# A change to a kernel

A Trainium2 kernel in Tile for eight cores. Each change is traced through the code before it is run; then its result is given, and at the end why.

## The inputs

From the reference program:

~~~python
kernel_name = 'mk_seq_postln_d1_jaxref_r4_3b8f8a'
~~~

The reference program's inputs, by name, type and shape, before any split over the cores:

~~~text
L0_attn_hidden_states: bfloat16 [8, 512, 512]
L0_attn_in_proj_w: bfloat16 [2048, 512]
L0_attn_conv_w: bfloat16 [1024, 4]
L0_attn_conv_b: bfloat16 [1024]
L0_attn_x_proj_w: bfloat16 [64, 1024]
L0_attn_dt_proj_w: bfloat16 [1024, 32]
L0_attn_dt_proj_b: bfloat16 [1024]
L0_attn_A_log: bfloat16 [1024, 16]
L0_attn_D: bfloat16 [1024]
L0_attn_out_proj_w: bfloat16 [512, 1024]
L0_ffn_gate_w: bfloat16 [8, 512]
L0_ffn_expert_w: bfloat16 [8, 512, 512]
L0_ffn_expert_b: bfloat16 [8, 512]
~~~

## The kernel

This version passes the check below. Parts that the changes do not touch are left out, as marked.

~~~python
from concourse import mybir
import concourse.bass as bass
F32 = mybir.dt.float32
BF = mybir.dt.bfloat16
FH = mybir.dt.float16
AF = mybir.ActivationFunctionType
ALU = mybir.AluOpType
AX = ("core_a", "core_b", "hbm")
T = 128
NCH = 4
M = 8
NS = 16
NG = NCH * M * 4
NPE = 8
def input_shard_spec():
    return {
        "L0_attn_hidden_states": (AX, None, None),
        "L0_ffn_expert_w": (AX, None, None),
        "L0_attn_out_proj_w": (None, AX),
    }
def kernel(tc, ins, outs):
    nc = tc.nc
    PS = bass.MemoryType.PSUM
    g = {k.split("_", 2)[2] if k.startswith("L0_attn") or k.startswith("L0_ffn") else k: v for k, v in ins.items()}
    hid, w_in, conv_w, conv_b = g["hidden_states"], g["in_proj_w"], g["conv_w"], g["conv_b"]
    w_x, w_dt, b_dt, A_log, D_, w_o = g["x_proj_w"], g["dt_proj_w"], g["dt_proj_b"], g["A_log"], g["D"], g["out_proj_w"]
    gate_w, ew, eb = g["gate_w"], g["expert_w"], g["expert_b"]
    out = outs[0]
    groups = [list(range(8))]
    from contextlib import ExitStack
    with ExitStack() as st:
        pool = lambda name, bufs, **k: st.enter_context(tc.tile_pool(name=name, bufs=bufs, **k))
        cst = pool("cst", 1)
        stg = pool("stg", 2)
        wk = pool("wk", 2)
        wk1 = pool("wk1", 1)
        wk3 = pool("wk3", 3)
        dr = pool("dr", 2, space=bass.MemoryType.DRAM)
        pA = pool("pA", 1, space=PS)
        pB = pool("pB", 2, space=PS)
        pY = pool("pY", 1, space=PS)
        pM = pool("pM", 4, space=PS)
        st.enter_context(tc.manual_schedule(engines=None))
        x_sb = cst.tile([128, NCH, 512], BF, name="x_sb")
        ident = cst.tile([128, 128], BF, name="ident")
        identh = cst.tile([128, 128], FH, name="identh")
        ones = cst.tile([128, T], BF, name="ones")
        cw16 = cst.tile([128, M, 5], BF, name="cw16")
        cw = cst.tile([128, M, 5], F32, name="cw")
        smallw = wk3.tile([128, 2048], BF, name="h")
        xpn = smallw[:, 0:1024]
        dtn = smallw[:, 1024:2048].rearrange("p (m k) -> p m k", m=M)
        al = cst.tile([128, M, NS], BF, name="al")
        A32 = cst.tile([128, M, NS], F32, name="A32")
        D16 = cst.tile([128, M], BF, name="D16")
        gwn = wk3.tile([128, 512], BF, name="te")
        ebp = cst.tile([128, 512], BF, name="ebp")
        bias1 = cst.tile([128, 1], F32, name="bias1")
        g16 = cst.tile([128, 128], BF, name="g16")
        wT = cst.tile([128, 4, 2048], BF, name="wT")
        wall = cst.tile([128, 8, 5, 512], BF, name="wall")
        Dw = cst.tile([128, M, 5, 128], BF, name="Dw")
        DA = cst.tile([128, M, NPE, 128], BF, name="DA")
        DD = cst.tile([128, M, 128], BF, name="DD")
        xpT = cst.tile([128, M, 128], BF, name="xpT")
        dtT = cst.tile([128, 1024], BF, name="dtT")
        gwT = cst.tile([128, 4, 128], BF, name="gwT")
        hl = cst.tile([128, M, NS], BF, name="hl")
        NDA = 8
        dAb = [cst.tile([128, 4, T], F32, name=f"dA{i}") for i in range(NDA)]
        py4 = pY.tile([128, 4, T], F32, name="py4")
        wxs = stg.tile([128, 8, 512], BF, name="stg")
        wzs = stg.tile([128, 8, 512], BF, name="stg")
        nc.sync.dma_start(out=x_sb[:, 0, :], in_=hid[0, 0:128, :])
        def ld_wx(i):
            nc.sync.dma_start(out=wxs[:, 2 * i:2 * i + 2, :], in_=w_in[256 * i:256 * i + 256, :].rearrange("(m p) k -> p m k", p=128))
# ... lines 77 to 103 left out
        def pmt(dt=F32, shape=(4, 128)):
            if wide[0]:
                alt[0] = (alt[0] + 1) % 7
                p, nm = [(pM, "pm"), (pB, "pb"), (pM, "pm"), (pA, "pa"), (pM, "pm"), (pB, "pb"), (pM, "pm")][alt[0]]
                return p.tile([128, *shape], dt, name=nm)
            return pM.tile([128, *shape], dt, name="pm")
        wide = [True]
        def acopy(d, s):
            nc.scalar.copy(d, s)
        def vcopy(d, s):
            nc.vector.tensor_copy(d, s)
        def transpose4(dst, srcs, ev, dt=BF):
            p = pmt(dt)
            for j, s in enumerate(srcs):
                nc.tensor.transpose(p[:, j, :], s, (ident if dt == BF else identh)[:])
            ev(dst, p[:])
        def load_exp_ln(sid=6):
            nc.scalar.add_instruction(mybir.InstLoadActFuncSet(name=nc.get_next_instruction_name(), act_func_set_id=sid, engine=mybir.EngineType.Activation))
        def prep_w(half, m, ev):
            src = wzs if half else wxs
            mm = half * 8 + m
            transpose4(wT[:, :, mm * 128:(mm + 1) * 128], [src[:, m, kt * 128:(kt + 1) * 128] for kt in range(4)], ev)
        def prep_Dw(hf):
            for m, k in [(m, k) for m in range(hf * 4, hf * 4 + 4) for k in range(4)] + [(m, 4) for m in range(hf * 4, hf * 4 + 4)]:
                if True:
                    nc.vector.tensor_scalar(out=Dw[:, m, k, :], in0=ident[:], scalar1=cw[:, m, k:k + 1], scalar2=None, op0=ALU.mult)
        def prep_Dw_p(hf):
            sl = slice(hf * 4, hf * 4 + 4)
            nc.gpsimd.tensor_tensor(out=Dw[:, sl], in0=ident[:].unsqueeze(1).unsqueeze(1).to_broadcast([128, 4, 5, 128]),
                                    in1=cw16[:, sl].unsqueeze(3).to_broadcast([128, 4, 5, 128]), op=ALU.mult)
        def prep_xpT(hf, ev):
            transpose4(xpT[:, hf * 4:hf * 4 + 4, :], [xpn[:, (hf * 4 + j) * 128:(hf * 4 + j + 1) * 128] for j in range(4)], ev)
        def prep_dtT(hf, ev):
            transpose4(dtT[:, hf * 512:(hf + 1) * 512].rearrange("p (j d) -> p j d", j=4), [dtn[:, hf * 4 + j, :] for j in range(4)], ev)
        def prep_DA_v(m):
            for i in range(NPE):
                n = i + 4 * (i // 4)
                nc.vector.tensor_scalar(out=DA[:, m, i, :], in0=ident[:], scalar1=A32[:, m, n:n + 1], scalar2=None, op0=ALU.mult)
        def prep_DA_p(m):
            for i in range(2):
                nc.gpsimd.tensor_tensor(out=DA[:, m, 4 * i:4 * i + 4, :], in0=ident[:].unsqueeze(1).to_broadcast([128, 4, 128]),
                                        in1=A32[:, m, 8 * i:8 * i + 4].unsqueeze(2).to_broadcast([128, 4, 128]), op=ALU.mult)
        def prep_DD():
            nc.gpsimd.tensor_tensor(out=DD[:], in0=ident[:].unsqueeze(1).to_broadcast([128, M, 128]),
                                    in1=D16[:].unsqueeze(2).to_broadcast([128, M, 128]), op=ALU.mult)
        own = {}
        def own_load():
            own["n"] = stg.tile([128, 8, 512], BF, name="stg")
            nc.sync.dma_start(out=own["n"][:, 0:4, :], in_=ew[0].rearrange("(a p) k -> p a k", p=128))
            nc.sync.dma_start(out=own["n"][:, 4, :].rearrange("p (a k) -> p a k", a=4), in_=w_o[:, :].rearrange("(a p) k -> p a k", p=128))
            nc.sync.dma_start(out=ebp[0:8, :], in_=eb[:, :])
            own["t"] = stg.tile([128, 8, 512], BF, name="stg")
        def own_T(i):
            n, t = own["n"], own["t"]
            if i < 4:
                srcs = [n[:, a, i * 128:(i + 1) * 128] for a in range(4)]
            else:
                srcs = [n[:, 4, a * 128:(a + 1) * 128] for a in range(4)]
            transpose4(t[:, i, :].rearrange("p (a o) -> p a o", a=4), srcs, vcopy)
        def own_send():
            with tc.collective(replica_groups=groups, shared_outs=[wall[:]], sems=1) as cc:
                (recv,) = cc.sems
                inc = cc.remote_dma_broadcast_einops(wall[:], own["t"][:, 0:5, :], remote_sem=recv, repeat="R p a f -> S p R a f")
                cc.wait_inc(recv, inc, acquire=[wall[:]])
        def prep_gate():
            transpose4(gwT[:], [gwn[:, kt * 128:(kt + 1) * 128] for kt in range(4)], acopy)
        S = [dict() for _ in range(NCH)]
        def pro_xT(c):
            s = S[c]
            s["xT"] = wk.tile([128, 4, T], BF, name="xT")
            transpose4(s["xT"][:], [x_sb[:, c, kt * 128:(kt + 1) * 128] for kt in range(4)], acopy)
            s["xin"] = wk.tile([128, M, 3 + T], FH, name="xin")
            if c == 0:
                nc.gpsimd.memset(s["xin"][:, :, 0:3], 0.0)
            else:
                nc.gpsimd.tensor_copy(s["xin"][:, :, 0:3], S[c - 1]["xin"][:, :, T:T + 3])
        def mm_w(c, p, j, m):
            for kt in range(4):
                nc.tensor.matmul(p[:, j, :], wT[:, kt, m * 128:(m + 1) * 128], S[c]["xT"][:, kt, :], start=(kt == 0), stop=(kt == 3))
        def pro_in(c, i, ev=acopy):
            s = S[c]
            if i % 2 == 0:
                s["pin"] = pmt()
            p = s["pin"]
            for j in (2 * (i % 2), 2 * (i % 2) + 1):
                mm_w(c, p, j, (i // 2) * 4 + j)
            if i % 2:
                hf = i // 2
                ev(s["xin"][:, hf * 4:hf * 4 + 4, 3:3 + T], p[:])
        def pro_conv(c, i):
            s = S[c]
            if i % 2 == 0:
                s["pc", i // 2] = pmt()
            p = s["pc", i // 2]
            for j in (2 * (i % 2), 2 * (i % 2) + 1):
                m = (i // 2) * 4 + j
                for k in range(4):
                    nc.tensor.matmul(p[:, j, :], Dw[:, m, k, :], s["xin"][:, m, k:k + T], start=(k == 0), stop=False)
                nc.tensor.matmul(p[:, j, :], Dw[:, m, 4, :], ones[:], start=False, stop=True)
        def pro_z(c, i):
            s = S[c]
            if i % 2 == 0:
                s["pz", i // 2] = pmt()
            for j in (2 * (i % 2), 2 * (i % 2) + 1):
                mm_w(c, s["pz", i // 2], j, 8 + (i // 2) * 4 + j)
            if i == 0:
                s["sz"] = wk.tile([128, M, T], FH, name="sz")
            if i % 2:
                hf = i // 2
                acopy(s["sz"][:, hf * 4:hf * 4 + 4, :], s["pz", hf][:])
        def silu_x(c, hf):
            s = S[c]
            if hf == 0:
                s["xc"] = wk.tile([128, M, T], FH, name="xc")
            nc.scalar.activation(s["xc"][:, hf * 4:hf * 4 + 4, :], s["pc", hf][:], AF.Silu)
        def silu_z(c):
            sz = S[c]["sz"]
            nc.scalar.activation(sz[:], sz[:], AF.Silu)
        def pro_silu(c):
            silu_x(c, 0)
            silu_x(c, 1)
            silu_z(c)
            load_exp_ln()
        def pro_xp(c):
            s = S[c]
            xc = s["xc"]
            p = pmt(F32, (512,))
            for m in range(M):
                nc.tensor.matmul(p[:, 0:T], xpT[:, m, :], xc[:, m, :], start=(m == 0), stop=(m == M - 1))
            for m in range(M):
                nc.tensor.matmul(p[:, T:T + NS], xc[:, m, :], xpT[:, m, 96:112], start=(m == 0), stop=(m == M - 1))
            s["dtC"] = wk.tile([128, T], BF, name="dtC")
            s["BT"] = wk.tile([128, NS], F32, name="BT")
            if c == 0:
                nc.vector.tensor_scalar(out=s["dtC"][:], in0=p[:, 0:T], scalar1=bias1[:], scalar2=None, op0=ALU.add)
                nc.vector.tensor_copy(s["BT"][:], p[:, T:T + NS])
            else:
                nc.scalar.activation(s["dtC"][:], p[:, 0:T], AF.Identity, bias=bias1[:])
                nc.scalar.copy(s["BT"][:], p[:, T:T + NS])
            cd = dr.tile([NS, T], BF, name="cd")
            nc.sync.dma_start(out=cd[:], in_=s["dtC"][64:80, :])
            s["Cb"] = wk.tile([128, NS, T], BF, name="Cb")
            nc.sync.dma_start(out=s["Cb"][:], in_=cd[:].partition_broadcast(128))
        def pro_Bd(c, q):
            s = S[c]
            if q == 0:
                s["Bd"] = wk.tile([128, NS, T], BF, name="Bd")
            if c == 0:
                for n in range(4 * q, 4 * q + 4):
                    nc.vector.tensor_scalar(out=s["Bd"][:, n, :], in0=ident[:], scalar1=s["BT"][:, n:n + 1], scalar2=None, op0=ALU.mult)
            else:
                nc.gpsimd.tensor_tensor(out=s["Bd"][:, 4 * q:4 * q + 4, :], in0=ident[:].unsqueeze(1).to_broadcast([128, 4, 128]),
                                        in1=s["BT"][:, 4 * q:4 * q + 4].unsqueeze(2).to_broadcast([128, 4, 128]), op=ALU.mult)
        def pro_dt(c, hf):
            s = S[c]
            if hf == 0:
                s["dl"] = wk.tile([128, M, T], BF, name="dl")
            p = pmt()
            for j in range(4):
                m = hf * 4 + j
                nc.tensor.matmul(p[:, j, :], dtT[:, m * 128:(m + 1) * 128], s["dtC"][:], start=True, stop=True)
            a = wk.tile([128, 4, T], F32, name="spa")
            nc.scalar.activation(a[:], p[:], AF.Abs)
            nc.scalar.activation(a[:], a[:], AF.Exp, scale=-1.0)
            nc.scalar.activation(a[:], a[:], AF.Ln, bias=1.0)
            s["spp", hf] = (p, a)
        def pro_sp(c, hf):
            s = S[c]
            p, a = s["spp", hf]
            sl = slice(hf * 4, hf * 4 + 4)
            nc.vector.scalar_tensor_tensor(out=s["dl"][:, sl, :], in0=p[:], scalar=0.0, in1=a[:], op0=ALU.max, op1=ALU.add)
            u = wk.tile([128, 4, T], BF, name="u")
            nc.vector.tensor_tensor(out=u[:], in0=s["dl"][:, sl, :], in1=s["xc"][:, sl, :], op=ALU.mult)
            s["u", hf] = u
        def pro_u(c, hf):
            s = S[c]
            if hf == 0:
                s["uT"] = wk.tile([128, 1024], BF, name="uT")
            transpose4(s["uT"][:, hf * 512:(hf + 1) * 512].rearrange("p (j d) -> p j d", j=4), [s["u", hf][:, j, :] for j in range(4)], acopy)
        def pro_da0(c):
            s = S[c]
            e = wk1.tile([128, M, NS], F32, name="e0")
            nc.gpsimd.tensor_tensor(out=e[:], in0=A32[:], in1=s["dl"][:, :, 0:1].to_broadcast([128, M, NS]), op=ALU.mult)
            s["da0"] = wk1.tile([128, M, NS], F32, name="da0")
            nc.scalar.activation(s["da0"][:], e[:], AF.Exp)
        gt = {}
        def on_pe(G):
            return G % 2 == 0
        def g_pa(G):
            c, m, q = G // 32, (G // 4) % 8, G % 4
            s = S[c]
            pa = pA.tile([128, 4, T], F32, name="pa")
            for j in range(4):
                nc.tensor.matmul(pa[:, j, :], DA[:, m, 2 * q + j, :], s["dl"][:, m, :], start=True, stop=True)
            s["pa", m, q] = pa
        def g_exp(G):
            c, m, q = G // 32, (G // 4) % 8, G % 4
            dA = dAb[G % NDA]
            if on_pe(G):
                nc.scalar.activation(dA[:, :, 1:], S[c]["pa", m, q][:, :, 1:], AF.Exp)
            else:
                for j in range(4):
                    n = 4 * q + j
                    nc.scalar.activation(dA[:, j, 1:], S[c]["dl"][:, m, 1:], AF.Exp, scale=A32[:, m, n:n + 1])
        def g_pb(G):
            c, m, q = G // 32, (G // 4) % 8, G % 4
            s = S[c]
            pb = pB.tile([128, 4, T], F32, name="pb")
            nc.tensor.matmul(pb[:].rearrange("p a t -> p (a t)"), s["uT"][:, m * 128:(m + 1) * 128],
                             s["Bd"][:, 4 * q:4 * q + 4, :].rearrange("p a t -> p (a t)"), start=True, stop=(c == 0))
            if c > 0:
                nc.tensor.matmul(pb[:, :, 0], ident[:], gt[c, m][:, 4 * q:4 * q + 4], start=False, stop=True)
            s["pb", m, q] = pb
        def g_gt(c, m):
            if 0 < c < NCH:
                gt[c, m] = wk3.tile([128, NS], BF, name="gt")
                nc.gpsimd.tensor_tensor(out=gt[c, m][:], in0=S[c]["da0"][:, m, :], in1=hl[:, m, :], op=ALU.mult)
        def g_scan(G):
            c, m, q = G // 32, (G // 4) % 8, G % 4
            s = S[c]
            if q == 0:
                s["h", m] = wk3.tile([128, NS, T], BF, name="h")
            nc.vector.tensor_tensor_scan(s["h", m][:, 4 * q:4 * q + 4, :].rearrange("p a t -> p (a t)"),
                                         dAb[G % NDA][:].rearrange("p a t -> p (a t)"), s["pb", m, q][:].rearrange("p a t -> p (a t)"),
                                         0.0, ALU.mult, ALU.add)
        def g_prod(G):
            c, m, q = G // 32, (G // 4) % 8, G % 4
            s = S[c]
            h = s["h", m]
            pr = wk3.tile([128, 8, T], BF, name="pr")
            k = 4 * (q - 1)
            eng = nc.vector if G == NG - 1 else nc.gpsimd
            eng.tensor_tensor(out=pr[:], in0=h[:, k:k + 8, :], in1=s["Cb"][:, k:k + 8, :], op=ALU.mult)
            s["pr", m, q] = pr
            if q == 3 and c + 1 < NCH:
                nc.gpsimd.tensor_copy(hl[:, m, :], h[:, :, T - 1])
        def g_py(G, half):
            c, m, q = G // 32, (G // 4) % 8, G % 4
            s = S[c]
            py = py4[:, m % 4, :]
            if q == 1 and half == 0:
                nc.tensor.matmul(py, DD[:, m, :], s["xc"][:, m, :], start=True, stop=False)
            for j in range(4 * half, 4 * half + 4):
                nc.tensor.matmul(py, ident[:], s["pr", m, q][:, j, :], start=False, stop=(q == 3 and j == 7))
        def g_gate(c, m):
            s = S[c]
            if m == 0:
                s["yg"] = wk.tile([128, M, T], BF, name="yg")
            nc.vector.tensor_tensor(out=s["yg"][:, m, :], in0=py4[:, m % 4, :], in1=s["sz"][:, m, :], op=ALU.mult)
        def ln_stats(src, eps=1e-5):
            st6 = wk1.tile([128, 6], F32, name="st6")
            mv = wk1.tile([128, 2], F32, name="mv")
            rs = wk.tile([128, 2], F32, name="rs")
            ve = wk.tile([128, 2], F32, name="ve")
# ... lines 358 to 365 left out
        def ln_apply(dst, src, rs):
            nc.scalar.activation(dst, src, AF.Identity, bias=rs[:, 1:2], scale=rs[:, 0:1])
        def epi_out(c, i):
            s = S[c]
            if i == 0:
                s["po"] = pmt(F32, (512,))
                nc.tensor.matmul(s["po"][:], ident[:], x_sb[:, c, :], start=True, stop=False)
            for m in ((0, 1), (2, 3, 4), (5, 6, 7))[i]:
                nc.tensor.matmul(s["po"][:], s["yg"][:, m, :], wall[:, m, 4, :], start=False, stop=(m == M - 1))
        def epi_ln1(c):
            s = S[c]
            s["rs1"] = ln_stats(s["po"][:])
            s["x1"] = wk1.tile([128, 512], FH, name="x1")
            ln_apply(s["x1"][:], s["po"][:], s["rs1"])
        def epi_x1T(c):
            s = S[c]
            s["x1T"] = wk1.tile([128, 4, T], FH, name="x1T")
            transpose4(s["x1T"][:], [s["x1"][:, kt * 128:(kt + 1) * 128] for kt in range(4)], acopy, FH)
        def epi_gate1(c):
            s = S[c]
            p = pmt(F32, (512,))
            for kt in range(4):
                nc.tensor.matmul(p[:, 0:8], s["x1T"][:, kt, :], gwT[:, kt, 0:8], start=(kt == 0), stop=(kt == 3))
            s["plg"] = p
        def epi_gate1b(c):
            s = S[c]
            p = s["plg"]
            lg = wk1.tile([128, 8], F32, name="lg")
            nc.vector.tensor_copy(lg[:], p[:, 0:8])
            t8 = wk1.tile([128, 8], F32, name="t8")
            nc.vector.max(t8[:], lg[:])
            nm = wk1.tile([128, 1], F32, name="nm")
            nc.vector.tensor_scalar(out=nm[:], in0=t8[:, 0:1], scalar1=-1.0, scalar2=None, op0=ALU.mult)
            e8 = wk1.tile([128, 8], F32, name="e8")
            nc.scalar.activation(e8[:], lg[:], AF.Exp, bias=nm[:])
            s["gate"] = (lg, t8, e8)
        def epi_gate2(c):
            s = S[c]
            lg, t8, e8 = s["gate"]
            ge = wk.tile([128, 8], F32, name="ge")
            sm = wk1.tile([128, 1], F32, name="sm")
            nc.vector.scalar_tensor_tensor(out=ge[:], in0=lg[:], scalar=t8[:, 1:2], in1=e8[:], op0=ALU.is_ge, op1=ALU.mult, accum_out=sm[:])
            nc.vector.reciprocal(sm[:], sm[:])
            nc.vector.tensor_scalar(out=ge[:], in0=ge[:], scalar1=sm[:], scalar2=None, op0=ALU.mult)
            s["ge"] = ge
            nc.vector.tensor_copy(g16[:, 0:8], ge[:])
        def epi_gate3(c):
            s = S[c]
            pt = pmt(BF)
            nc.tensor.transpose(pt[:, 0, :], g16[:], ident[:])
            s["gT"] = wk1.tile([128, 128], BF, name="gT")
            nc.scalar.copy(s["gT"][:], pt[:, 0, :])
        def epi_moe_mm(c, e):
            s = S[c]
            p = pmt(F32, (512,))
            for kt in range(4):
                nc.tensor.matmul(p[:], s["x1T"][:, kt, :], wall[:, e, kt, :], start=(kt == 0), stop=(kt == 3))
            s["pe", e] = p
        def epi_moe_ev(c, e):
            s = S[c]
            if e in DVE_E:
                if e == 1:
                    s["acc"] = wk1.tile([128, 512], FH, name="acc")
                nc.vector.scalar_tensor_tensor(out=s["acc"][:], in0=s["pe", e][:], scalar=s["ge"][:, e:e + 1],
                                               in1=(s["x1"] if e == 1 else s["acc"])[:], op0=ALU.mult, op1=ALU.add)
            else:
                te = wk3.tile([128, 512], BF, name="te")
                nc.scalar.activation(te[:], s["pe", e][:], AF.Copy, scale=s["ge"][:, e:e + 1])
                s["te", e] = te
        def epi_moe_pf(c, alone=False):
            s = S[c]
            s["pf"] = pmt(F32, (512,))
            nc.tensor.matmul(s["pf"][:], s["gT"][:], ebp[:], start=True, stop=alone)
        def epi_moe_acc(c, e):
            s = S[c]
            if e == 7:
                nc.tensor.matmul(s["pf"][:], identh[:], s["acc"][:], start=False, stop=True)
            elif e not in DVE_E:
                nc.tensor.matmul(s["pf"][:], ident[:], s["te", e][:], start=False, stop=False)
        def epi_fin(c):
            s = S[c]
            rs = ln_stats(s["pf"][:])
            s["res"] = wk1.tile([128, 512], BF, name="res")
            ln_apply(s["res"][:], s["pf"][:], rs)
        def epi_send(c):
            s = S[c]
            ev = stg.tile([128, 8, 512], BF, name="stg")
            with tc.collective(replica_groups=groups, shared_outs=[ev[:]], sems=1) as cc:
                (recv,) = cc.sems
                inc = cc.remote_dma_broadcast_einops(ev[:], s["res"][:], remote_sem=recv, repeat="R p f -> S p R f")
                cc.wait_inc(recv, inc, acquire=[ev[:]])
            s["ev"] = ev
        def epi_store(c):
            nc.sync.dma_start(out=out[:, c * 128:(c + 1) * 128, :].rearrange("r p f -> p r f"), in_=S[c]["ev"][:])
        def U(cost, gap, f, *a, act=0.0, ps=0, need=0):
            def run():
                f(*a)
            run.nm = getattr(f, '__name__', '') + str(a)
            run.act, run.ps, run.need = act, ps, max(need, ps)
            return (cost, gap, run)
        EPACE = [0.0, 13000.0, 13000.0]
        def two(i):
            return dict(ps=1 if i % 2 == 0 else -1, act=0.43 if i % 2 else 0.0)
        def pro_phase1(c):
            L = [U(264, 0, pro_xT, c, act=0.43, need=1)]
            L += [U(528, 2 if i == 0 else 0, pro_in, c, i, **two(i)) for i in range(4)]
            L += [U(528, 0, pro_z, c, i, **two(i)) for i in range(4)]
            L += [U(660, 0, pro_conv, c, i, ps=1 - i % 2) for i in range(4)]
            return L
        def pro_phase2(c):
            A = [U(1100, 2, pro_xp, c, act=0.3, need=1), U(264, 2, pro_dt, c, 0, act=1.4, ps=1), U(264, 0, pro_dt, c, 1, act=1.4, ps=1),
                 U(0, 3, pro_sp, c, 0, ps=-1), U(0, 0, pro_sp, c, 1, ps=-1), U(0, 0, pro_da0, c, act=0.2)]
            B = [U(0, 0, pro_Bd, c, 0), U(264, 1, pro_u, c, 0, act=0.43, need=1), U(0, 0, pro_Bd, c, 1), U(264, 0, pro_u, c, 1, act=0.43, need=1),
                 U(0, 0, pro_Bd, c, 2), U(0, 0, pro_Bd, c, 3)]
            return A, B
        def weave(A, B):
            out_ = []
            na, nb = len(A), len(B)
            ib = 0
            for ia, a in enumerate(A):
                out_.append(a)
                while ib * na < (ia + 1) * nb and ib < nb:
                    out_.append(B[ib])
                    ib += 1
            return out_ + B[ib:]
        def epi_units(c):
            def ev(e):
                return U(0, 1, epi_moe_ev, c, e, act=0.0 if e in DVE_E else 0.52, ps=-1)
            def mm(e):
                return U(1060, 0, epi_moe_mm, c, e, ps=1)
            L = [U(800, 0, epi_out, c, 0, ps=1), U(800, 0, epi_out, c, 1), U(800, 0, epi_out, c, 2), U(0, 1, epi_ln1, c, act=0.95, ps=-1),
                 U(264, 3, epi_x1T, c, act=0.43, need=1), U(100, 2, epi_gate1, c, ps=1), mm(0),
                 U(0, 2, epi_gate1b, c, act=0.2, ps=-1), mm(1), U(0, 1, epi_gate2, c), U(60, 1, epi_gate3, c, act=0.15, need=1), U(264, 1, epi_moe_pf, c, ps=1)]
            for e in range(8):
                L.append(ev(e))
                if e + 2 < 8:
                    L.append(mm(e + 2))
                if e > 0 and (e - 1) not in DVE_E:
                    L.append(U(264, 0, epi_moe_acc, c, e - 1))
            L += [U(264, 1, epi_moe_acc, c, 7), U(0, 1, epi_fin, c, act=0.95, ps=-1), U(0, 2, epi_send, c), U(0, 5, epi_store, c)]
            return L
        def pro_list(c):
            L = []
            P1 = pro_phase1(c + 1) if c + 1 < NCH else []
            if c == 0:
                pw = [U(264, 0, prep_w, 1, m, vcopy, need=1) for m in range(8)]
                L += [U(264, 0, pro_dt, 0, 1, act=1.4, ps=1), P1.pop(0)] + pw[0:3] + [U(0, 1, pro_sp, 0, 1, ps=-1), U(264, 1, pro_u, 0, 1, act=0.43, need=1)]
                L += pw[3:]
                L += [U(528, 1 if i == 0 else 0, pro_z, 0, i, **two(i)) for i in range(4)] + P1[0:4]
                P1 = P1[4:]
                L.append(U(0, "hole3", lambda: [silu_z(0), load_exp_ln(), S[0].update(zdone=True)]))
                L.append(U(0, 0, own_load))
            if c + 1 == NCH:
                return L
            A, B = pro_phase2(c + 1)
            if c > 0:
                P1 = P1[:5] + [U(0, "s8", lambda: None)] + P1[5:]
            L += P1 + [U(0, "hole4", pro_silu, c + 1, ps=-2)]
            L += A + (B if c > 0 else weave(B, [U(264, 0, own_T, i, need=1) for i in range(5)] + [U(264, 0, prep_gate, act=0.43, need=1)] + [U(0, 0, own_send)]))
            return L
        DVE_E = (1, 4, 7)
        ASC = 0.72
        DBG = True
# ... lines 529 to 531 left out
        for m in range(4):
            prep_w(0, m, acopy if m != 3 else vcopy)
            if m == 0:
                for mm, k in [(mm, k) for mm in range(4) for k in range(4)]:
                    nc.vector.tensor_scalar(out=Dw[:, mm, k, :], in0=ident[:], scalar1=cw[:, mm, k:k + 1], scalar2=None, op0=ALU.mult)
        prep_Dw_p(1)
        pro_in(0, 0)
        for m in range(4, 6):
            prep_w(0, m, vcopy if m == 4 else acopy)
        pro_in(0, 1)
        nc.vector.tensor_copy(cw[:, :, 4:5], cw16[:, :, 4:5])
        for mm in range(4):
            nc.vector.tensor_scalar(out=Dw[:, mm, 4, :], in0=ident[:], scalar1=cw[:, mm, 4:5], scalar2=None, op0=ALU.mult)
        nc.scalar.activation(A32[:], al[:], AF.Exp)
        load_exp_ln(18)
        for m in range(6, 8):
            prep_w(0, m, vcopy)
        nc.vector.tensor_scalar(out=A32[:], in0=A32[:], scalar1=-1.0, scalar2=None, op0=ALU.mult)
        for m in range(2, 4):
            prep_DA_p(m)
        prep_DD()
        pro_in(0, 2)
        pro_conv(0, 0)
        pro_in(0, 3, vcopy)
        pro_conv(0, 1)
        silu_x(0, 0)
        prep_xpT(0, vcopy)
        prep_xpT(1, vcopy)
        pro_conv(0, 2)
        pro_conv(0, 3)
        silu_x(0, 1)
        load_exp_ln()
        prep_dtT(0, vcopy)
        prep_dtT(1, vcopy)
        prep_DA_v(0)
        pro_xp(0)
        pro_dt(0, 0)
        for q in range(4):
            pro_Bd(0, q)
        pro_sp(0, 0)
# ... lines 572 to 576 left out
        nc.gpsimd.tensor_copy(identh[:], ident[:])
        wide[0] = False
        LE = NDA - 2
        npa = 0
        exp_done = {-1: 0.0, -2: 0.0}
        act_free = 0.0
        for n in range(2):
            g_exp(n)
            exp_done[n] = 0.0
            npa += 1
        g_pb(0)
        PYL = 4
        GDL = 2
        pq, eq, gates = [], [], []
        psum = [0]
        state = {"p": [0.0, 0.0, 9, 0.0], "e": [0.0, 0.0, 9, 0.0]}
        def pop(q, key, limit, here, k, force):
            nonlocal act_free
            stt = state[key]
            used = 0.0
            while q:
                cost, gap, f = q[0]
                hole = 0
                if gap == "s8":
                    if k < 6:
                        break
                elif isinstance(gap, str):
                    hole = int(gap[4:])
                    if npa - G < 5 and not force:
                        break
                elif not force:
                    if stt[2] < min(gap, 1) or (gap and G < stt[3] - 0.3):
                        break
                    if f.act >= 0.9 and npa - G < 4:
                        break
                if psum[0] + f.need > 4:
                    break
                if cost and not force and (stt[0] + cost / 2 > limit or (here + used and here + used + cost > 1500)):
                    break
                q.pop(0)
                f()
                if DBG:
                    print('DBG', key, G // 32, k, npa - G, round(act_free - G, 2), f.nm, psum[0])
                act_free = max(act_free, G) + ASC * (hole + f.act)
                psum[0] += f.ps
                stt[0] += cost
                used += cost
                stt[2] = 0
                if hole or f.act:
                    stt[3] = act_free
                elif gap:
                    stt[3] = 0.0
            return used
        for G in range(NG + PYL + 3 + GDL):
            k = G % 32
            c = G // 32
            if k == 0 and G < NG:
                assert not pq, len(pq)
                pq = pro_list(c)
                state["p"] = [0.0, sum(u[0] for u in pq), 9, 0.0]
            if k == 6 and 0 < c < NCH:
                eq += epi_units(c - 1)
                state["e"][1] += sum(u[0] for u in epi_units(c - 1))
            P = G - PYL - 2 - GDL
            if P >= 0 and P % 4 == 3:
                gates.append((P // 32, (P // 4) % 8))
            while gates and (gates[0][0] > 0 or S[0].get("zdone")):
                g_gate(*gates.pop(0))
            if G + 1 < NG:
                g_pb(G + 1)
            emitted = 0
            while npa < NG and npa <= G + LE and emitted < 2:
                if on_pe(npa):
                    if exp_done.get(npa - 2, 0.0) > G + 0.5 and npa > G + 1:
                        break
                    g_pa(npa)
                g_exp(npa)
                act_free = max(act_free, G) + ASC * (0.45 if on_pe(npa) else 1.1)
                exp_done[npa] = act_free
                npa += 1
                emitted += 1
            if G < NG:
                g_scan(G)
                if G % 4 == 3 and G + 5 < NG and G >= 27:
                    g_gt((G + 5) // 32, ((G + 5) // 4) % 8)
                if G % 2 == 1:
                    g_prod(G)
            for half in range(2):
                P = G - PYL - half
                if P >= 0 and P % 2 == 1 and P < NG:
                    g_py(P, half)
            if G >= NG:
                for key in state:
                    state[key][2] += 1
                pop(eq, "e", 1e9, 0.0, 31, False)
                continue
            for key in state:
                state[key][2] += 1
            PEND = 20.0
            here = pop(pq, "p", state["p"][1] * (k + 1) / PEND, 0.0, k, k >= 28)
            if eq:
                if c < NCH - 1:
                    lim = EPACE[c] * (k - 5) / 26.0 + sum(EPACE[1:c])
                else:
                    lim = sum(EPACE) + (state["e"][1] - sum(EPACE)) * (k + 1) / 26.0
                pop(eq, "e", lim, here, k, False)
            if k == 31:
                print("DBG", c, len(eq), state["e"])
        c = NCH - 1
        def filler(n):
            while eq and n > 0:
                u = eq.pop(0)
                u[2]()
                n -= max(u[0], 1)
        for i in range(3):
            epi_out(c, i)
        epi_ln1(c)
        filler(4000)
        epi_x1T(c)
        filler(1000)
        wide[0] = True
        epi_gate1(c)
        epi_gate1b(c)
        filler(1e9)
        for e in range(3):
            epi_moe_mm(c, e)
        epi_gate2(c)
        epi_gate3(c)
        epi_moe_pf(c, True)
        s = S[c]
        acc = wk.tile([128, 512], F32, name="spa")
        nc.vector.tensor_tensor(out=acc[:], in0=s["pf"][:], in1=s["x1"][:], op=ALU.add)
        for e in range(8):
            if e + 3 < 8:
# ... lines 711 to 717 left out
~~~

## The check

Each version is built for the chip and then run in the instruction-level simulator with its race detector on. The run must end, and the outputs must be finite and agree with the reference within bounds. A version can fail by a data race, a semaphore race, a deadlock, NaN or inf, wrong values, a read of memory that it has not written, or a refusal by the build. The simulator fills memory that was never written with NaN and refuses most reads of bytes that still belong to an earlier tile. Tile gives a tile its slot at its first write; tiles of one tag take their slots in the order in which the code first writes them, while other ready work may be reordered; a deadlock over slots is found when the kernel is built. The race detector takes semaphore waits and drains, with what follows from them, as order. Queue order serves between TensorE's matmuls and transposes, except in the row-tile case below; on another engine it does not order a compute instruction's write after an earlier compute instruction's read, whatever the distance. It also counts as data races, when nothing orders them, two engines on one PSUM bank and 32-partition quadrant, reads included; two matmuls from different row tiles of one tiling mode into one bank and quadrant; and two Pool instructions in which different Q7 cores both read or both write the same 16 partitions, the cores being counted from each operand's start partition. A wait on an engine's compute instruction covers its earlier compute instructions. Most reads of SBUF or PSUM bytes last written under another tensor's name are refused, padding included.

## Change 1, to the kernel above

~~~diff
--- before.py
+++ after.py
@@ -27,6 +27,7 @@
     gate_w, ew, eb = g["gate_w"], g["expert_w"], g["expert_b"]
     out = outs[0]
     groups = [list(range(8))]
+    NPM = 4
     from contextlib import ExitStack
     with ExitStack() as st:
         pool = lambda name, bufs, **k: st.enter_context(tc.tile_pool(name=name, bufs=bufs, **k))
@@ -37,9 +38,9 @@
         wk3 = pool("wk3", 3)
         dr = pool("dr", 2, space=bass.MemoryType.DRAM)
         pA = pool("pA", 1, space=PS)
-        pB = pool("pB", 2, space=PS)
+        pB = pool("pB", 7 - 1 - NPM, space=PS)
         pY = pool("pY", 1, space=PS)
-        pM = pool("pM", 4, space=PS)
+        pM = pool("pM", NPM, space=PS)
         st.enter_context(tc.manual_schedule(engines=None))
         x_sb = cst.tile([128, NCH, 512], BF, name="x_sb")
         ident = cst.tile([128, 128], BF, name="ident")
@@ -182,34 +183,30 @@
                 nc.tensor.matmul(p[:, j, :], wT[:, kt, m * 128:(m + 1) * 128], S[c]["xT"][:, kt, :], start=(kt == 0), stop=(kt == 3))
         def pro_in(c, i, ev=acopy):
             s = S[c]
-            if i % 2 == 0:
+            hf, j = i // 4, i % 4
+            if j == 0:
                 s["pin"] = pmt()
-            p = s["pin"]
-            for j in (2 * (i % 2), 2 * (i % 2) + 1):
-                mm_w(c, p, j, (i // 2) * 4 + j)
-            if i % 2:
-                hf = i // 2
-                ev(s["xin"][:, hf * 4:hf * 4 + 4, 3:3 + T], p[:])
-        def pro_conv(c, i):
-            s = S[c]
-            if i % 2 == 0:
-                s["pc", i // 2] = pmt()
-            p = s["pc", i // 2]
-            for j in (2 * (i % 2), 2 * (i % 2) + 1):
-                m = (i // 2) * 4 + j
-                for k in range(4):
-                    nc.tensor.matmul(p[:, j, :], Dw[:, m, k, :], s["xin"][:, m, k:k + T], start=(k == 0), stop=False)
-                nc.tensor.matmul(p[:, j, :], Dw[:, m, 4, :], ones[:], start=False, stop=True)
+            mm_w(c, s["pin"], j, i)
+            if j == 3:
+                ev(s["xin"][:, hf * 4:hf * 4 + 4, 3:3 + T], s["pin"][:])
+        def pro_conv(c, m):
+            s = S[c]
+            hf, j = m // 4, m % 4
+            if j == 0:
+                s["pc", hf] = pmt()
+            p = s["pc", hf]
+            for k in range(4):
+                nc.tensor.matmul(p[:, j, :], Dw[:, m, k, :], s["xin"][:, m, k:k + T], start=(k == 0), stop=False)
+            nc.tensor.matmul(p[:, j, :], Dw[:, m, 4, :], ones[:], start=False, stop=True)
         def pro_z(c, i):
             s = S[c]
-            if i % 2 == 0:
-                s["pz", i // 2] = pmt()
-            for j in (2 * (i % 2), 2 * (i % 2) + 1):
-                mm_w(c, s["pz", i // 2], j, 8 + (i // 2) * 4 + j)
+            hf, j = i // 4, i % 4
+            if j == 0:
+                s["pz", hf] = pmt()
+            mm_w(c, s["pz", hf], j, 8 + i)
             if i == 0:
                 s["sz"] = wk.tile([128, M, T], FH, name="sz")
-            if i % 2:
-                hf = i // 2
+            if j == 3:
                 acopy(s["sz"][:, hf * 4:hf * 4 + 4, :], s["pz", hf][:])
         def silu_x(c, hf):
             s = S[c]
@@ -228,8 +225,12 @@
             s = S[c]
             xc = s["xc"]
             p = pmt(F32, (512,))
+            s["pxp"] = p
             for m in range(M):
                 nc.tensor.matmul(p[:, 0:T], xpT[:, m, :], xc[:, m, :], start=(m == 0), stop=(m == M - 1))
+        def pro_xp2(c):
+            s = S[c]
+            xc, p = s["xc"], s["pxp"]
             for m in range(M):
                 nc.tensor.matmul(p[:, T:T + NS], xc[:, m, :], xpT[:, m, 96:112], start=(m == 0), stop=(m == M - 1))
             s["dtC"] = wk.tile([128, T], BF, name="dtC")
@@ -415,12 +416,12 @@
             nc.tensor.transpose(pt[:, 0, :], g16[:], ident[:])
             s["gT"] = wk1.tile([128, 128], BF, name="gT")
             nc.scalar.copy(s["gT"][:], pt[:, 0, :])
-        def epi_moe_mm(c, e):
-            s = S[c]
-            p = pmt(F32, (512,))
-            for kt in range(4):
-                nc.tensor.matmul(p[:], s["x1T"][:, kt, :], wall[:, e, kt, :], start=(kt == 0), stop=(kt == 3))
-            s["pe", e] = p
+        def epi_moe_mm(c, e, half=None):
+            s = S[c]
+            if half != 1:
+                s["pe", e] = pmt(F32, (512,))
+            for kt in (range(4) if half is None else range(2 * half, 2 * half + 2)):
+                nc.tensor.matmul(s["pe", e][:], s["x1T"][:, kt, :], wall[:, e, kt, :], start=(kt == 0), stop=(kt == 3))
         def epi_moe_ev(c, e):
             s = S[c]
             if e in DVE_E:
@@ -457,23 +458,24 @@
             s["ev"] = ev
         def epi_store(c):
             nc.sync.dma_start(out=out[:, c * 128:(c + 1) * 128, :].rearrange("r p f -> p r f"), in_=S[c]["ev"][:])
-        def U(cost, gap, f, *a, act=0.0, ps=0, need=0):
+        def U(cost, gap, f, *a, act=0.0, ps=0, need=0, tag=None, after=()):
             def run():
                 f(*a)
             run.nm = getattr(f, '__name__', '') + str(a)
-            run.act, run.ps, run.need = act, ps, max(need, ps)
+            run.head = False
+            run.act, run.ps, run.need, run.tag, run.after = act, ps, max(need, ps), tag, after
             return (cost, gap, run)
-        EPACE = [0.0, 13000.0, 13000.0]
-        def two(i):
-            return dict(ps=1 if i % 2 == 0 else -1, act=0.43 if i % 2 else 0.0)
+        def four(i, act=0.43):
+            return dict(ps={0: 1, 3: -1}.get(i % 4, 0), act=act if i % 4 == 3 else 0.0)
         def pro_phase1(c):
             L = [U(264, 0, pro_xT, c, act=0.43, need=1)]
-            L += [U(528, 2 if i == 0 else 0, pro_in, c, i, **two(i)) for i in range(4)]
-            L += [U(528, 0, pro_z, c, i, **two(i)) for i in range(4)]
-            L += [U(660, 0, pro_conv, c, i, ps=1 - i % 2) for i in range(4)]
+            L += [U(264, 2 if i == 0 else 0, pro_in, c, i, **four(i)) for i in range(8)]
+            L += [U(330, 0, pro_conv, c, i, ps=int(i % 4 == 0)) for i in range(4)]
+            L += [U(264, 0, pro_z, c, i, **four(i)) for i in range(8)]
+            L += [U(330, 0, pro_conv, c, i, ps=int(i % 4 == 0)) for i in range(4, 8)]
             return L
         def pro_phase2(c):
-            A = [U(1100, 2, pro_xp, c, act=0.3, need=1), U(264, 2, pro_dt, c, 0, act=1.4, ps=1), U(264, 0, pro_dt, c, 1, act=1.4, ps=1),
+            A = [U(528, 2, pro_xp, c, ps=1), U(528, 0, pro_xp2, c, act=0.3, ps=-1), U(264, 2, pro_dt, c, 0, act=1.4, ps=1), U(264, 0, pro_dt, c, 1, act=1.4, ps=1),
                  U(0, 3, pro_sp, c, 0, ps=-1), U(0, 0, pro_sp, c, 1, ps=-1), U(0, 0, pro_da0, c, act=0.2)]
             B = [U(0, 0, pro_Bd, c, 0), U(264, 1, pro_u, c, 0, act=0.43, need=1), U(0, 0, pro_Bd, c, 1), U(264, 0, pro_u, c, 1, act=0.43, need=1),
                  U(0, 0, pro_Bd, c, 2), U(0, 0, pro_Bd, c, 3)]
@@ -490,19 +492,25 @@
             return out_ + B[ib:]
         def epi_units(c):
             def ev(e):
-                return U(0, 1, epi_moe_ev, c, e, act=0.0 if e in DVE_E else 0.52, ps=-1)
+                return U(0, 0, epi_moe_ev, c, e, act=0.0 if e in DVE_E else 0.52, ps=-1, tag=f"ev{e}", after=((f"mm{e}", 1), ("g2", 1)))
             def mm(e):
-                return U(1060, 0, epi_moe_mm, c, e, ps=1)
-            L = [U(800, 0, epi_out, c, 0, ps=1), U(800, 0, epi_out, c, 1), U(800, 0, epi_out, c, 2), U(0, 1, epi_ln1, c, act=0.95, ps=-1),
-                 U(264, 3, epi_x1T, c, act=0.43, need=1), U(100, 2, epi_gate1, c, ps=1), mm(0),
-                 U(0, 2, epi_gate1b, c, act=0.2, ps=-1), mm(1), U(0, 1, epi_gate2, c), U(60, 1, epi_gate3, c, act=0.15, need=1), U(264, 1, epi_moe_pf, c, ps=1)]
+                return [U(530, 0, epi_moe_mm, c, e, 0, ps=1, after=(("xt", 0),)), U(530, 0, epi_moe_mm, c, e, 1, tag=f"mm{e}")]
+            L = [U(800, 0, epi_out, c, 0, ps=1), U(800, 0, epi_out, c, 1), U(800, 0, epi_out, c, 2, tag="o"),
+                 U(0, 0, epi_ln1, c, act=0.95, ps=-1, tag="ln", after=(("o", 1),)),
+                 U(264, 0, epi_x1T, c, act=0.43, need=1, tag="xt", after=(("ln", 1),)),
+                 U(100, 0, epi_gate1, c, ps=1, tag="g1", after=(("xt", 0),)), *mm(0),
+                 U(0, 0, epi_gate1b, c, act=0.2, ps=-1, tag="g1b", after=(("g1", 1),)), *mm(1), U(0, 0, epi_gate2, c, tag="g2", after=(("g1b", 0.5),)),
+                 U(60, 0, epi_gate3, c, act=0.15, need=1, tag="g3", after=(("g2", 1),)), U(264, 0, epi_moe_pf, c, ps=1, after=(("g3", 0.2),))]
             for e in range(8):
                 L.append(ev(e))
                 if e + 2 < 8:
-                    L.append(mm(e + 2))
+                    L += mm(e + 2)
                 if e > 0 and (e - 1) not in DVE_E:
-                    L.append(U(264, 0, epi_moe_acc, c, e - 1))
-            L += [U(264, 1, epi_moe_acc, c, 7), U(0, 1, epi_fin, c, act=0.95, ps=-1), U(0, 2, epi_send, c), U(0, 5, epi_store, c)]
+                    L.append(U(264, 0, epi_moe_acc, c, e - 1, after=((f"ev{e-1}", 0),)))
+            L += [U(264, 0, epi_moe_acc, c, 7, tag="acc", after=(("ev7", 1),)), U(0, 0, epi_fin, c, act=0.95, ps=-1, tag="fin", after=(("acc", 1),)),
+                  U(0, 0, epi_send, c, tag="send", after=(("fin", 1),)), U(0, 0, epi_store, c, after=(("send", 4),))]
+            for i in range(14):
+                L[i][2].head = True
             return L
         def pro_list(c):
             L = []
@@ -511,15 +519,15 @@
                 pw = [U(264, 0, prep_w, 1, m, vcopy, need=1) for m in range(8)]
                 L += [U(264, 0, pro_dt, 0, 1, act=1.4, ps=1), P1.pop(0)] + pw[0:3] + [U(0, 1, pro_sp, 0, 1, ps=-1), U(264, 1, pro_u, 0, 1, act=0.43, need=1)]
                 L += pw[3:]
-                L += [U(528, 1 if i == 0 else 0, pro_z, 0, i, **two(i)) for i in range(4)] + P1[0:4]
-                P1 = P1[4:]
+                L += [U(264, 1 if i == 0 else 0, pro_z, 0, i, **four(i)) for i in range(8)] + P1[0:8]
+                P1 = P1[8:]
                 L.append(U(0, "hole3", lambda: [silu_z(0), load_exp_ln(), S[0].update(zdone=True)]))
                 L.append(U(0, 0, own_load))
             if c + 1 == NCH:
                 return L
             A, B = pro_phase2(c + 1)
             if c > 0:
-                P1 = P1[:5] + [U(0, "s8", lambda: None)] + P1[5:]
+                P1 = P1[:13] + [U(0, "s8", lambda: None)] + P1[13:]
             L += P1 + [U(0, "hole4", pro_silu, c + 1, ps=-2)]
             L += A + (B if c > 0 else weave(B, [U(264, 0, own_T, i, need=1) for i in range(5)] + [U(264, 0, prep_gate, act=0.43, need=1)] + [U(0, 0, own_send)]))
             return L
@@ -535,10 +543,12 @@
                 for mm, k in [(mm, k) for mm in range(4) for k in range(4)]:
                     nc.vector.tensor_scalar(out=Dw[:, mm, k, :], in0=ident[:], scalar1=cw[:, mm, k:k + 1], scalar2=None, op0=ALU.mult)
         prep_Dw_p(1)
-        pro_in(0, 0)
+        for i in range(2):
+            pro_in(0, i)
         for m in range(4, 6):
             prep_w(0, m, vcopy if m == 4 else acopy)
-        pro_in(0, 1)
+        for i in range(2, 4):
+            pro_in(0, i)
         nc.vector.tensor_copy(cw[:, :, 4:5], cw16[:, :, 4:5])
         for mm in range(4):
             nc.vector.tensor_scalar(out=Dw[:, mm, 4, :], in0=ident[:], scalar1=cw[:, mm, 4:5], scalar2=None, op0=ALU.mult)
@@ -550,21 +560,26 @@
         for m in range(2, 4):
             prep_DA_p(m)
         prep_DD()
-        pro_in(0, 2)
-        pro_conv(0, 0)
-        pro_in(0, 3, vcopy)
-        pro_conv(0, 1)
+        for i in range(4, 6):
+            pro_in(0, i)
+        for i in range(2):
+            pro_conv(0, i)
+        for i in range(6, 8):
+            pro_in(0, i, vcopy)
+        for i in range(2, 4):
+            pro_conv(0, i)
         silu_x(0, 0)
         prep_xpT(0, vcopy)
         prep_xpT(1, vcopy)
-        pro_conv(0, 2)
-        pro_conv(0, 3)
+        for i in range(4, 8):
+            pro_conv(0, i)
         silu_x(0, 1)
         load_exp_ln()
         prep_dtT(0, vcopy)
         prep_dtT(1, vcopy)
         prep_DA_v(0)
         pro_xp(0)
+        pro_xp2(0)
         pro_dt(0, 0)
         for q in range(4):
             pro_Bd(0, q)
@@ -577,6 +592,8 @@
         nc.gpsimd.tensor_copy(identh[:], ident[:])
         wide[0] = False
         LE = NDA - 2
+        CMAX = 1000.0
+        BUD = [700.0, 750.0, 750.0, 720.0]
         npa = 0
         exp_done = {-1: 0.0, -2: 0.0}
         act_free = 0.0
@@ -589,54 +606,58 @@
         GDL = 2
         pq, eq, gates = [], [], []
         psum = [0]
-        state = {"p": [0.0, 0.0, 9, 0.0], "e": [0.0, 0.0, 9, 0.0]}
-        def pop(q, key, limit, here, k, force):
+        rel = []
+        res = {}
+        stt = {"p": [9, 0.0], "e": [9, 0.0]}
+        done = {"p": 0.0, "e": 0.0}
+        def ready(q, key, k, force):
+            cost, gap, f = q[0]
+            if psum[0] + f.need + sum(t > G for t in rel) > NPM:
+                return False
+            if gap == "s8":
+                return k >= 6
+            if isinstance(gap, str):
+                return force or npa - G >= 5
+            if force:
+                return True
+            if any(G < res[t] + lag for t, lag in f.after):
+                return False
+            if stt[key][0] < min(gap, 1) or (gap and G < stt[key][1] - 0.3):
+                return False
+            return f.act < 0.9 or npa - G >= 4
+        def emit(q, key, k):
             nonlocal act_free
-            stt = state[key]
-            used = 0.0
-            while q:
-                cost, gap, f = q[0]
-                hole = 0
-                if gap == "s8":
-                    if k < 6:
-                        break
-                elif isinstance(gap, str):
-                    hole = int(gap[4:])
-                    if npa - G < 5 and not force:
-                        break
-                elif not force:
-                    if stt[2] < min(gap, 1) or (gap and G < stt[3] - 0.3):
-                        break
-                    if f.act >= 0.9 and npa - G < 4:
-                        break
-                if psum[0] + f.need > 4:
-                    break
-                if cost and not force and (stt[0] + cost / 2 > limit or (here + used and here + used + cost > 1500)):
-                    break
-                q.pop(0)
-                f()
-                if DBG:
-                    print('DBG', key, G // 32, k, npa - G, round(act_free - G, 2), f.nm, psum[0])
-                act_free = max(act_free, G) + ASC * (hole + f.act)
-                psum[0] += f.ps
-                stt[0] += cost
-                used += cost
-                stt[2] = 0
-                if hole or f.act:
-                    stt[3] = act_free
-                elif gap:
-                    stt[3] = 0.0
-            return used
+            cost, gap, f = q.pop(0)
+            f()
+            hole = int(gap[4:]) if isinstance(gap, str) and gap[0] == "h" else 0
+            if DBG:
+                print('DBG', key, G // 32, k, npa - G, round(act_free - G, 2), f.nm, psum[0], round(credit, 0))
+            act_free = max(act_free, G) + ASC * (hole + f.act)
+            psum[0] += f.ps
+            rel[:] = [t for t in rel if t > G]
+            if f.act or hole:
+                for _ in range(max(-f.ps, 1 if f.need > f.ps == 0 else 0)):
+                    rel.append(act_free)
+            done[key] += cost
+            if f.tag:
+                res[f.tag] = act_free if f.act else G
+            stt[key][0] = 0
+            if hole or f.act:
+                stt[key][1] = act_free
+            elif gap:
+                stt[key][1] = 0.0
+            return cost
+        credit = 0.0
         for G in range(NG + PYL + 3 + GDL):
             k = G % 32
             c = G // 32
             if k == 0 and G < NG:
                 assert not pq, len(pq)
                 pq = pro_list(c)
-                state["p"] = [0.0, sum(u[0] for u in pq), 9, 0.0]
+                stt["p"] = [9, 0.0]
+                done["p"] = 0.0
             if k == 6 and 0 < c < NCH:
                 eq += epi_units(c - 1)
-                state["e"][1] += sum(u[0] for u in epi_units(c - 1))
             P = G - PYL - 2 - GDL
             if P >= 0 and P % 4 == 3:
                 gates.append((P // 32, (P // 4) % 8))
@@ -645,7 +666,7 @@
             if G + 1 < NG:
                 g_pb(G + 1)
             emitted = 0
-            while npa < NG and npa <= G + LE and emitted < 2:
+            while npa < NG and npa <= G + LE and emitted < 2 and (npa < 32 or "da0" in S[npa // 32]):
                 if on_pe(npa):
                     if exp_done.get(npa - 2, 0.0) > G + 0.5 and npa > G + 1:
                         break
@@ -665,23 +686,26 @@
                 P = G - PYL - half
                 if P >= 0 and P % 2 == 1 and P < NG:
                     g_py(P, half)
+            for key in stt:
+                stt[key][0] += 1
             if G >= NG:
-                for key in state:
-                    state[key][2] += 1
-                pop(eq, "e", 1e9, 0.0, 31, False)
                 continue
-            for key in state:
-                state[key][2] += 1
-            PEND = 20.0
-            here = pop(pq, "p", state["p"][1] * (k + 1) / PEND, 0.0, k, k >= 28)
-            if eq:
-                if c < NCH - 1:
-                    lim = EPACE[c] * (k - 5) / 26.0 + sum(EPACE[1:c])
-                else:
-                    lim = sum(EPACE) + (state["e"][1] - sum(EPACE)) * (k + 1) / 26.0
-                pop(eq, "e", lim, here, k, False)
+            credit = min(credit + BUD[c], CMAX)
+            force = k >= 26
+            while pq or eq:
+                first = "p" if pq else "e"
+                pick = None
+                for key in (first, "e" if first == "p" else "p"):
+                    q = pq if key == "p" else eq
+                    fo = force and key == "p"
+                    if q and ready(q, key, k, fo) and (fo or q[0][0] == 0 or credit >= q[0][0] / 2):
+                        pick = key
+                        break
+                if pick is None:
+                    break
+                credit -= emit(pq if pick == "p" else eq, pick, k)
             if k == 31:
-                print("DBG", c, len(eq), state["e"])
+                print("DBG", c, len(eq), credit)
         c = NCH - 1
         def filler(n):
             while eq and n > 0:
@@ -690,6 +714,8 @@
                 n -= max(u[0], 1)
         for i in range(3):
             epi_out(c, i)
+        while len(eq) > 10:
+            filler(1)
         epi_ln1(c)
         filler(4000)
         epi_x1T(c)
~~~

### Trace

1. The diff in order.
   - `NPM = 4`; `pB` gets 7 - 1 - 4 = 2 bufs and `pM` gets 4.
   - `pro_in`, `pro_conv` and `pro_z` go from two m's per call to one (8 calls each). One PSUM tile still holds four m's.
   - `pro_xp` is split and passes its tile through `s["pxp"]`.
   - `epi_moe_mm` gains halves.
   - `U` gains `tag` and `after`. `four` replaces `two`, and conv 0-3 moves ahead of z in `pro_phase1`.
   - `epi_units` uses tags and lags. `pro_list` slices become 8 and 13.
   - Preamble calls are unrolled.
   - `pop` becomes `ready`/`emit` with `credit`, `rel` and `res`; force starts at k 26.
   - The exp loop gains `"da0" in S[npa // 32]`.
   - Pops for G >= NG are gone, and the tail gains `while len(eq) > 10: filler(1)`.

2. Banks: pA 1 + pB 2 + pY 1 + pM 4 = 8, each tile at most 2 KiB. That is the whole PSUM and the numbers are unchanged.

3. Indices. `pro_in(c, i)`: i=0 allocates, j=0..3 fill, and i=3 evacuates rows 0:4. i=4 allocates again and i=7 evacuates rows 4:8. `pro_z` uses `8 + i`, so 8..15, and `sz` is made at i=0. `pro_conv` m=0 and m=4 allocate. In the preamble, `pro_in` 0-1 and 2-3 read wT columns m 0..3, prepared by the first loop. 4..7 come after `prep_w` 6-7. conv 0-1 follows `pro_in(0, 3)`, which wrote xin 0:4, and conv 4-7 follows `pro_in(0, 7, vcopy)`. Every read has a writer ahead of it, and `pmt` calls keep their order, so the wide rotation is unchanged.

4. Does splitting accumulation groups break a sum? Another unit's matmul may fall between `epi_moe_mm` half 0 (`start` at kt=0) and half 1 (`stop` at kt=3). The Trainium skill states that `first_mm` clears only the bank it writes, and each live `pm` tile is its own bank. In `pro_xp2` the second group starts in the same bank after the first has finished; bits are cleared and data stays. The sums are intact.

5. Slices. P1 is xT, in×8, conv×4, z×8, conv×4. At c=0 xT is popped, `P1[0:8]` is the eight `pro_in`, and conv and z stay. At c>0, `P1[:13]` = 1+8+4, so s8 stands before z0. Nothing is lost or doubled.

6. Can a fifth `pm` tile be asked for before a release is written? `ready` refuses when `psum[0] + f.need + sum(...) > NPM`. Counts: in/z +1 at 0, -1 at 3; conv +1 twice, `pro_silu` -2; xp +1, xp2 -1; dt +1 twice, sp -1 twice. In eq: out +1, ln1 -1, g1 +1, mm0 +1, g1b -1, mm1 +1, pf +1, giving 3; after that ev -1, mm +1. eq never holds over 3 and its next unit at 3 is a releasing ev. pq's holders also end in releasing units, so neither queue can starve the other. All units are consistent.

7. Could `res[t]` miss a key? eq is in order, and every `after` names an earlier unit: mm after xt, ev after mm and g2, `acc` e-1 after `ev{e-1}`. Stale values from an earlier chunk are overwritten first. `credit` is assigned before any `emit`. The names resolve.

8. The exp guard: can `g_scan(G)` precede `g_exp(G)`? At k=0 `assert not pq` means da0 of that chunk was emitted; with npa=32 at G=32, `npa > G + 1` is false, so group 32 is issued before its scan. `g_gt(1, 0)` at G=27 needs da0 by the end of k=26, and `g_pb(32)` at G=31 needs uT and Bd. Force from 26 drops credit and gaps, leaving only the PSUM test. For c=0, about 15.6k of cost at 700 a tick is near k 22, and no eq is present to hold banks. This is an estimate.

9. A sharper question is `da0`, one slot in `wk1`. `pro_da0(2)` during c=1 writes on ScalarE and must wait for Pool's `g_gt(1, 7)`, which is written at k=23. Emitted too early, ScalarE would block exps that scans, and so Pool's `g_prod(21)` ahead of that `g_gt`, need: a cycle. Running the scheduler for c=1 with 750 a tick:
   - k=0 xT; k=1 in0-3; k=2 in4-6; k=3 in7, conv0; k=5 conv3.
   - k=6 s8, z0-3; k=8 z7, conv4; k=10 conv7 and `pro_silu`, act_free about 13.2.
   - xp waits for G >= 12.9, so k=13, xp2 at k=14; dt0 and dt1 near k=17, act_free about 20.3.
   - sp0 has gap 3 and waits for about 20.0, so sp0, sp1 and da0 fall at about k=20.

   By then npa is about 26, so exp 21 is ahead of da0 on ScalarE, and `g_pb(21)` was written at G=20 before the pops. Pool reaches `g_gt(1, 7)` with no need of anything behind da0. No cycle on this schedule, with several ticks of margin.

10. The same question for `sz` (two slots): z3's copy at k=6 of c=1 writes chunk 2's slot, held by chunk 0 until `g_gate(0, 7)` at k=7. That gate needs py4 from `g_py(31)`, written at G=35-36, and scans up to 38, whose exps and pb were issued earlier. ScalarE waits on VectorE, and VectorE waits on nothing after that copy. Acyclic.

11. The tail. eq is no longer drained for G >= NG. `epi_out(3)` takes a fourth `pm` at most, beside eq's 3. `len(eq) > 10` runs until mm7a heads the list; ev1, the last reader of chunk 2's `x1` (one slot), is then written before `epi_ln1(3)`. The remaining ten cost about 1.9k, so `filler(4000)` finishes them, mm7 included, before `epi_x1T(3)` rewrites `x1T`. Without the added loop x1 would be at risk; that line closes it.

12. `yg` has two slots: `g_gate(3, 0)` at G=107 reuses chunk 1's, whose `epi_out` is in the c=2 queue. Per chunk, pq of about 9.3k plus eq of about 13k is under 24k, so those units, first in their list, precede it. `ln_stats` is partly left out and untouched.

13. Weighing: no operand, dtype or engine changes. Every moved read follows its writer, and bank counting matches allocation. The riskiest access is da0's single-slot write ahead of `g_gt(c, 7)`, closed by sp0's gap of 3 after both dt units, which holds it near k=20. The residue is the hand-estimated schedule (a late da0 or a bank refusal under force). The forecast is a pass.

Verdict before the run: it passes the check (chance of passing: 77 in 100).

### Result

The version passed the check.

## Why change 1 passed

A near version deadlocked:

~~~text
concourse.bass_interp.DeadlockException: Deadlock detected!
Tile x1_3474 (needed by I-3475, InstActivation from kernel.py::368) is waiting for a slot of tag 'x1' (without tag= or offset=, a tile's tag is its name) of pool 'wk1' (bufs=1); all of that tag's slots are held by x1_3458.
If the tiles on a line above must be live at the same time, raise bufs= for their tag or give some of them another tag.
Core 0, ins I-3478, InstMatmult from kernel.py::119 deadlocked waiting for instruction I-3475, InstActivation from kernel.py::368 to complete in instruction I-3478
[cut]
~~~

From that version to this one (the hunks that bear on the fault; 9 others are left out):

~~~diff
--- before.py
+++ after.py
@@ -585,7 +593,6 @@
         wide[0] = False
         LE = NDA - 2
-        PEND = 20.0
         CMAX = 1000.0
-        BUD = [620.0, 720.0, 720.0, 620.0]
+        BUD = [700.0, 750.0, 750.0, 720.0]
         npa = 0
         exp_done = {-1: 0.0, -2: 0.0}
@@ -683,6 +694,5 @@
             force = k >= 26
             while pq or eq:
-                pline = ptotal * min((k + 1) / PEND, 1.0)
-                first = "p" if pq and (done["p"] < pline or not eq) else "e"
+                first = "p" if pq else "e"
                 pick = None
                 for key in (first, "e" if first == "p" else "p"):
@@ -705,4 +715,6 @@
         for i in range(3):
             epi_out(c, i)
+        while len(eq) > 10:
+            filler(1)
         epi_ln1(c)
         filler(4000)
~~~

The weakest place is the tail. `x1` has one slot in `wk1`, and `epi_ln1(3)` is called from straight-line code while chunk 2's units may still sit in `eq`. The last reader of chunk 2's `x1` is `epi_moe_ev(2, 1)` (`s["x1"] if e == 1`). If it is written after `epi_ln1(3)`, a new tile's first write waits for a release that lies behind it.

The near version's message shows such a wait: `x1_3474`, needed by the `InstActivation` I-3475, waits for `x1_3458`, the only slot's holder. `eq` is first in, first out, so a chunk's ev1 always precedes the next chunk's `epi_ln1` there, and only the straight-line `epi_ln1(3)` can overtake one: these are chunks 2 and 3, the holder being chunk 3's tile and the waiting one chunk 2's, whose `epi_ln1` `filler` wrote after `epi_ln1(3)`. That the stalled `InstMatmult` I-3478 was a transpose that `filler` wrote next is likely; the message does not say so.

What closes it is `while len(eq) > 10: filler(1)` before `epi_ln1(c)`. A chunk queues 43 units, and the last ten begin with `mm(7)`'s first half, so ev1 is always written first. `BUD` rises from 620/720/720/620 to 700/750/750/720 and the `pline` choice goes, which alters the backlog; only the loop bounds it. Whether the loop body ran is not printed.

The kernel before this change drained `eq` with a limit of 1e9 on the ticks `G >= NG`. That a slot is given at first write is stated in the check; that the old tile still holds it is what the message reports.

On a chip. No chip run of this version is shown, and a pass in the simulator leaves that open.

The trace in hindsight. Step 11 decided it: it named `x1`'s single slot, ev1 as last reader, and the added loop. Its counts hold: mm7's first half heads the last ten, which cost 1,852.

False: step 6, "its next unit at 3 is a releasing ev": after `pf` that is so, but after a first `epi_moe_mm` half the next unit is the second half, and after some second halves it is an `epi_moe_acc`, both with `ps` 0; neither needs a bank, so the conclusion stands. Step 12's "pq of about 9.3k" is only a little high: 264 + 2112 + 2640 + 2112 + 1584 + 528 = 9,240, and its bound stands. Step 13 called `da0` the riskiest access; the near version's fault was at `x1`.

Step 9's tick table and step 10's k=6 are hand estimates; the pass settles that no slot cycle arose at `da0`, `sz` or `yg`, not those ticks. Part of `ln_stats` stayed unseen.

To carry over. When a change alters how a queue of deferred work is drained, check, for each single-slot tag that later straight-line code rewrites, that the queue's last reader of the old tile is always written first, whatever backlog the pacing leaves.
